# A change to a kernel

A Trainium2 kernel in raw Bass. Each change is traced through the code before it is run; then its result is given, and at the end why.

## The inputs

From the reference program:

~~~python
kernel_name = 'mk_adaln_d1_jaxref_r8_0d29f3'
_drawn_inputs = setup_inputs
def setup_inputs(seed: int=0):
    np.random.seed(seed)
    _w = jnp.asarray
    def _L0_attn_setup():
        import jax, jax.numpy as jnp
        import numpy as np
        EPS = 1.1920929e-07
        def _rms(x):
            return x * jax.lax.rsqrt(jnp.mean(x * x, axis=-1, keepdims=True) + EPS)
        key = jax.random.key(seed)
        k0, k1, k2, k3 = jax.random.split(key, 4)
        B, S, D, DFF = (4, 256, 256, 1024)
        x = jax.random.normal(k0, (B, S, D), dtype=jnp.float32)
        w_qkv = jax.random.normal(k1, (3 * D, D), dtype=jnp.float32) * 0.02
        w_swiglu = jax.random.normal(k2, (2 * DFF, D), dtype=jnp.float32) * 0.02
        w_out = jax.random.normal(k3, (D, DFF), dtype=jnp.float32) * 0.02
        return {'x': x, 'w_qkv': w_qkv, 'w_swiglu': w_swiglu, 'w_out': w_out}
    _L0_attn_in = _L0_attn_setup()
    def _L0_ffn_setup():
        import jax, jax.numpy as jnp
        import numpy as np
        DIM_IN = 256
        DIM_HIDDEN = 1024
        key = jax.random.key(seed)
        k_x, k_g, k_u, k_d = jax.random.split(key, 4)
        s_in = 1.0 / np.sqrt(DIM_IN)
        s_hid = 1.0 / np.sqrt(DIM_HIDDEN)
        x = jax.random.normal(k_x, (4, 256, DIM_IN), dtype=jnp.float32)
        w_gate = jax.random.uniform(k_g, (DIM_HIDDEN, DIM_IN), jnp.float32, -s_in, s_in)
        w_up = jax.random.uniform(k_u, (DIM_HIDDEN, DIM_IN), jnp.float32, -s_in, s_in)
        w_down = jax.random.uniform(k_d, (DIM_IN, DIM_HIDDEN), jnp.float32, -s_hid, s_hid)
        return {'x': x, 'w_gate': w_gate, 'w_up': w_up, 'w_down': w_down}
    _L0_ffn_in = _L0_ffn_setup()
    _L0_c = _w((lambda *s: np.random.randn(*s).astype(np.float32) * 0.05)(1, 256))
    _L0_wmod = _w((lambda *s: np.random.randn(*s).astype(np.float32) * 0.05)(256, 6 * 256) * 256 ** (-0.5))
    _d = {'L0_attn_x': _L0_attn_in['x'], 'L0_attn_w_qkv': _L0_attn_in['w_qkv'], 'L0_attn_w_swiglu': _L0_attn_in['w_swiglu'], 'L0_attn_w_out': _L0_attn_in['w_out'], 'L0_ffn_w_gate': _L0_ffn_in['w_gate'], 'L0_ffn_w_up': _L0_ffn_in['w_up'], 'L0_ffn_w_down': _L0_ffn_in['w_down'], 'L0_c': _L0_c, 'L0_wmod': _L0_wmod}
    _x0 = _d['L0_attn_x']
    _d['L0_attn_x'] = jax.random.normal(jax.random.fold_in(jax.random.key(seed), 1), (1, 2048, 256), dtype=_x0.dtype)
    del _x0
    return _d
def setup_inputs(seed=0):
    import zlib
    import numpy as np
    out = dict(_drawn_inputs(seed))
    spreads = {}
    factors = {'L0_attn_w_qkv': 8.0,
     'L0_attn_w_swiglu': 8.0,
     'L0_attn_w_out': 8.0,
     'L0_ffn_w_gate': 8.0,
     'L0_ffn_w_up': 8.0,
     'L0_ffn_w_down': 8.0}
    for name, (base, spread) in spreads.items():
        noise = np.random.default_rng([zlib.crc32(name.encode()), seed]).standard_normal(out[name].shape)
        drawn = base * np.exp(spread * noise) if base else spread * noise
        out[name] = jnp.asarray(drawn.astype(out[name].dtype))
    for name, factor in factors.items():
        out[name] = (out[name] * factor).astype(out[name].dtype)
    return out
~~~

## The kernel

This version passes the check below. Parts that the changes do not touch are left out, as marked.

~~~python
import concourse.bass as bass
from concourse import mybir
from contextlib import ExitStack
P = 128
S, D, F = 2048, 256, 1024
CH = 512
NC = S // CH
TT = CH // P
KD = D // P
J = F // P
LN_EPS = 1e-05
RMS_EPS = 1.1920929e-07
CUM_EPS = 1e-06
GATE_MIN = 0.25
MIX, FFN = 0, 1
BLOCKS = [(MIX, 0)]
for _c in range(NC - 1):
    BLOCKS += [(MIX, _c + 1), (FFN, _c)]
BLOCKS.append((FFN, NC - 1))
NB = len(BLOCKS)
LAG = 2
HS_SLOTS = LAG + 1
PROJECT_IN = {1: 2, 3: 3}
SCAN_IN = {0: 1, 2: 2, 4: 3}
SCAN_AT = {0: 2, 2: 1, 4: 1}
TRANSIT = [(w, 0) for w in "hqkvs"] + [(w, 1) for w in "hqkvs"]
for _b in range(1, NB + 1):
    _mix = BLOCKS[_b - 1][0] == MIX
    if _b in PROJECT_IN:
        TRANSIT += [("back", _b - 1)] + [(w, PROJECT_IN[_b]) for w in "hqk"]
        TRANSIT += [("x", BLOCKS[_b - 1][1])] * _mix + [("v", PROJECT_IN[_b])]
    else:
        TRANSIT += [("s", SCAN_IN.get(_b))] * (_b in SCAN_IN) + [("back", _b - 1)]
        TRANSIT += [("x", BLOCKS[_b - 1][1])] * _mix
def turn(what, which):
    return TRANSIT.index((what, which))
def adaln_kernel(nc, x_d, c_d, wmod_d, wqkv_d, wmix_up_d, wmix_out_d, wffn_up_d, wffn_down_d, out_d):
    f32, f32r = mybir.dt.float32, mybir.dt.float32r
    ACT, ALU = mybir.ActivationFunctionType, mybir.AluOpType
    ctx = ExitStack()
    with ctx:
# ... lines 42 to 66 left out
        out_fm = place("out_fm", [P, KD, CH], f32)
# ... lines 68 to 71 left out
        q_fm, k_fm, v_fm = (place(n, [P, KD, CH], f32) for n in ("q_fm", "k_fm", "v_fm"))
        sq_q = place("sq_q", [P, KD, CH], f32, offset=names["hs_tok"])
# ... lines 74 to 81 left out
        mod_scale, mod_shift, gate_tok = (place(n, [P, D], f32) for n in ("mod_scale", "mod_shift", "gate_tok"))
# ... lines 83 to 102 left out
        def pb(name):
            return ctx.enter_context(nc.psum_tensor(name, [P, CH], f32))
        gate_ps = [pb(f"gate_ps{n}") for n in range(2)]
# ... lines 106 to 108 left out
        r_q = sq_q[:, 0, :]
        def k_squares(c):
            return sq_k0 if c == 0 else sq_k
        def sem(name):
            return ctx.enter_context(nc.semaphore(name))
# ... lines 114 to 119 left out
        mod_ps_ok, mod_ok, cols_ok = sem("mod_ps_ok"), sem("mod_ok"), sem("cols_ok")
# ... lines 121 to 125 left out
        resid_ok = sem("resid_ok")
        tr_full = [sem(f"tr_full{n}") for n in range(2)]
        tr_free = [sem(f"tr_free{n}") for n in range(2)]
        h_hi_ok, h_lo_ok = sem("h_hi_ok"), sem("h_lo_ok")
        sq_ok, ss_ok, qkv_ok = sem("sq_ok"), sem("ss_ok"), sem("qkv_ok")
        rk_ok, rq_ok, kn_ok, qn_ok, w_ok, e_ok = (sem(n) for n in ("rk_ok", "rq_ok", "kn_ok", "qn_ok", "w_ok", "e_ok"))
        recip_ok, y_ok, y_hi_ok, y_lo_ok = (sem(n) for n in ("recip_ok", "y_ok", "y_hi_ok", "y_lo_ok"))
        gate_full, up_full, silu_ok, hid_ok, hid_hi_ok, hid_lo_ok, down_done = (
            sem(n) for n in ("gate_full", "up_full", "silu_ok", "hid_ok", "hid_hi_ok", "hid_lo_ok", "down_done"))
        out_taken, x2_ok, stats2_ok, rstd2_ok = sem("out_taken"), sem("x2_ok"), sem("stats2_ok"), sem("rstd2_ok")
        x2_fm_ok, x2_hi_ok, x2_lo_ok = sem("x2_fm_ok"), sem("x2_hi_ok"), sem("x2_lo_ok")
        final_ok, stored = sem("final_ok"), sem("stored")
        def sums_of_squares(engine, wait_ge, link, c):
            for n, (what, sq) in enumerate((("q", sq_q), ("k", k_squares(c)))):
                for f in range(KD):
                    wait_ge(tr_free[f], turn(what, c) + 1)
                if c >= 1:
                    wait_ge(tr_full[n], turn("s", c - 1) + 1)
                link(engine.tensor_tensor(sq[:, 0, :], sq[:, 0, :], sq[:, 1, :], ALU.add))
                link(engine.tensor_scalar(ss_hi[:, n, :], sq[:, 0, :], 1.0, 0.0, ALU.mult, ALU.add))
                engine.tensor_tensor(ss_lo[:, n, :], sq[:, 0, :], ss_hi[:, n, :].bitcast(f32), ALU.subtract).then_inc(ss_ok, 1)
        def y_of(engine, wait_ge, c):
            for f in range(KD):
                wait_ge(recip_ok, KD * c + f + 1)
                engine.tensor_tensor(v_fm[:, f, :], v_fm[:, f, :], q_fm[:, f, :], ALU.mult).then_inc(y_ok, 1)
            for f in range(KD):
                wait_ge(y_hi_ok, KD * c + f + 1)
                engine.tensor_tensor(y_lo[:, f, :], v_fm[:, f, :], y_hi[:, f, :].bitcast(f32), ALU.subtract).then_inc(y_lo_ok, 1)
        block = ctx.enter_context(nc.Block())
        @block.sync
        def _(sp):
# ... lines 157 to 163 left out
            for n in range(2):
                sp.dma_start(up_raw[MIX][:, n * half:(n + 1) * half], wmix_up_d[:, n * half:(n + 1) * half]).then_inc(up_in[MIX], 16)
            sp.dma_start(down_raw[MIX][:, :, :], wmix_out_d).then_inc(down_in[MIX], 16)
            sp.dma_start(tok[:, 1], tok_v[:, 1]).then_inc(tok_in[1], 16)
            for n in range(2):
# ... lines 169 to 173 left out
            for c in range(NC):
                for f in range(2):
                    sp.wait_ge(tr_free[f], turn("back", BLOCKS.index((FFN, c))) + 1)
                    sp.dma_start(out_v[:, c, 2 * f:2 * f + 2], tok[:, c, 2 * f:2 * f + 2]).then_inc(stored, 16)
            sp.wait_ge(stored, 16 * 2 * NC)
        @block.tensor
        def _(pe):
            def modulation():
                pe.wait_ge(wide_ok, KD)
                pe.wait_ge(wmod_in[0], 16)
                for k in range(KD):
                    last = nc.tensor.matmul(gate_ps[0][:, :], silu_c_wide[:, k, :], wmod[:, k, 0:2 * D], start=k == 0, stop=k == KD - 1)
                last.then_inc(mod_ps_ok, 1)
            def modulation_rest():
                pe.wait_ge(wmod_in[1], 16)
                for k in range(KD):
                    last = nc.tensor.matmul(gate_ps[1][:, 0:D], silu_c_wide[:, k, :], wmod[:, k, 2 * D:3 * D], start=k == 0, stop=k == KD - 1)
                last.then_inc(mod_ps_ok, 1)
                for m in range(2, 6):
                    for f in range(KD):
                        for k in range(KD):
                            col = m * D + f * P
                            last = nc.tensor.matmul(up_ps[0][:, m * KD + f:m * KD + f + 1], wmod[:, k, col:col + P],
                                                    silu_c[:, k:k + 1], start=k == 0, stop=k == KD - 1)
                last.then_inc(mod_ps_ok, 1)
            def transit_transpose(what, which, src):
                n = turn(what, which)
                for f in range(KD):
                    if n >= 1:
                        pe.wait_ge(tr_free[f], n)
                    for t in range(TT):
                        last = nc.tensor.transpose(tr_ps[f][:, t * P:(t + 1) * P], src[:, t, f * P:(f + 1) * P], ident[:, :])
                    last.then_inc(tr_full[f], 1)
            def transit_h(c):
                pe.wait_ge(hs_ok, c + 1)
                transit_transpose("h", c, hs_tok)
            def transit_x(c):
                pe.wait_ge(x2_ok, c + 1)
                transit_transpose("x", c, x2_tok)
            def transit_back(b):
                n = turn("back", b)
                pe.wait_ge(out_taken, KD * (b + 1))
                for g in range(2):
                    pe.wait_ge(tr_free[g], n)
                    for u in range(2):
                        for f in range(KD):
                            col = (u * KD + f) * P
                            tt = 2 * g + u
                            last = nc.tensor.transpose(tr_ps[g][:, col:col + P], out_fm[:, f, tt * P:(tt + 1) * P], ident[:, :])
                    last.then_inc(tr_full[g], 1)
            def project(what, c):
                part = "qkv".index(what)
                n = turn(what, c)
                if what == "q":
                    for f in range(KD):
                        pe.wait_ge(tr_free[f], turn("h", c) + 1)
                if c == 0:
                    pe.wait_ge(wqkv_lo_ok, part + 1)
                for f in range(KD):
                    pe.wait_ge(tr_free[f], n)
                    cols_f = slice(f * P, (f + 1) * P)
                    for k in range(KD):
                        nc.tensor.matmul(tr_ps[f][:, :], wqkv_hi[:, part, k, cols_f], h_hi[:, k, :], start=k == 0, stop=False)
                        nc.tensor.matmul(tr_ps[f][:, :], wqkv_hi[:, part, k, cols_f], h_lo[:, k, :], start=False, stop=False)
                        last = nc.tensor.matmul(tr_ps[f][:, :], wqkv_lo[:, part, k, cols_f], h_hi[:, k, :], start=False, stop=k == KD - 1)
                    last.then_inc(tr_full[f], 1)
            def sums(c):
                n = turn("s", c)
                for f in range(2):
                    pe.wait_ge(ss_ok, 2 * c + f + 1)
                    pe.wait_ge(tr_free[f], n)
                    nc.tensor.matmul(tr_ps[f][:, :], ones_r[:, :], ss_hi[:, f, :], start=True, stop=False)
                    nc.tensor.matmul(tr_ps[f][:, :], ones_r[:, :], ss_lo[:, f, :], start=False, stop=True).then_inc(tr_full[f], 1)
# ... lines 247 to 263 left out
            def down_tile(t):
                b, j = divmod(t, J)
                layer, c = BLOCKS[b]
                pe.wait_ge(hid_lo_ok, t + 1)
                if c == 0:
                    pe.wait_ge(w_lo_ok[layer], 2 * j + 2)
                if j == 0 and b >= 1:
                    pe.wait_ge(out_taken, KD * b)
                hi, lo = down_hi[layer], down_lo[layer]
                s = t % HS_SLOTS
                for f in range(KD):
                    cols_f = slice(f * P, (f + 1) * P)
                    nc.tensor.matmul(out_ps[f][:, :], hi[:, j, cols_f], hid_hi[:, s, :], start=j == 0, stop=False)
                    nc.tensor.matmul(out_ps[f][:, :], hi[:, j, cols_f], hid_lo[:, s, :], start=False, stop=False)
                    last = nc.tensor.matmul(out_ps[f][:, :], lo[:, j, cols_f], hid_hi[:, s, :], start=False, stop=j == J - 1)
                last.then_inc(down_done, 1)
            modulation()
            modulation_rest()
            pe.wait_ge(ident_ok, 1)
            transit_h(0)
            pe.wait_ge(ones_ok, 1)
            for what in "qkv":
                project(what, 0)
            sums(0)
            transit_h(1)
            pe.wait_ge(cols_ok, 1)
            for t in range(NB * J):
                b, j = divmod(t, J)
                hidden_tile(t)
                if t >= LAG:
                    down_tile(t - LAG)
                if b == 0:
                    if j < 3:
                        project("qkv"[j], 1)
                    if j == 2:
                        sums(1)
                elif b in PROJECT_IN:
                    c = PROJECT_IN[b]
                    if j == 2:
                        transit_back(b - 1)
                    if j == 3:
                        transit_h(c)
                    if j in (4, 5):
                        project("qk"[j - 4], c)
                    if j == 6 and BLOCKS[b - 1][0] == MIX:
                        transit_x(BLOCKS[b - 1][1])
                    if j == 7:
# ... lines 311 to 327 left out
        def _(act):
            def take_h(c):
                n = turn("h", c)
                for f in range(KD):
                    act.wait_ge(tr_full[f], n + 1)
                    nc.scalar.activation(h_hi[:, f, :], tr_ps[f][:, :], ACT.Copy).then_inc(h_hi_ok, 1)
            def take_squares(what, c):
                dst, sq = (q_fm, sq_q) if what == "q" else (k_fm, k_squares(c))
                n = turn(what, c)
                if c >= 1 and what == "q":
                    act.wait_ge(y_ok, KD * c)
                if c >= 1 and what == "k":
                    act.wait_ge(recip_ok, KD * c)
                    act.wait_ge(resid_ok, c + 1)
                for f in range(KD):
                    act.wait_ge(tr_full[f], n + 1)
                    nc.scalar.activation(dst[:, f, :], tr_ps[f][:, :], ACT.Copy).then_inc(qkv_ok, 1)
                    nc.scalar.activation(sq[:, f, :], tr_ps[f][:, :], ACT.Square).then_inc(tr_free[f], 1)
            def take_v(c):
                n = turn("v", c)
                if c >= 1:
                    act.wait_ge(y_lo_ok, KD * c)
                for f in range(KD):
                    act.wait_ge(tr_full[f], n + 1)
                    nc.scalar.activation(v_fm[:, f, :], tr_ps[f][:, :], ACT.Copy).then_inc(tr_free[f], 1)
            def rms_factors(c):
                n = turn("s", c)
                r_k = k_squares(c)[:, 0, :]
                for f, r in ((1, r_k), (0, r_q)):
                    act.wait_ge(tr_full[f], n + 1)
                    nc.scalar.activation(r, tr_ps[f][:, :], ACT.Ln, scale=1.0 / D, bias=eps_col[:, :]).then_inc(tr_free[f], 1)
                act.wait_ge(tr_free[1], n + 1)
                nc.scalar.activation(r_k, r_k, ACT.Exp, scale=-0.5).then_inc(rk_ok, 1)
                act.wait_ge(tr_free[0], n + 1)
                nc.scalar.activation(r_q, r_q, ACT.Exp, scale=-0.5).then_inc(rq_ok, 1)
            def exp_k(c):
                for f in range(KD):
                    act.wait_ge(kn_ok, KD * c + f + 1)
                    nc.scalar.activation(k_fm[:, f, :], k_fm[:, f, :], ACT.Exp).then_inc(w_ok, 1)
            def exp_q(c):
                for f in range(KD):
                    act.wait_ge(qn_ok, KD * c + f + 1)
                    nc.scalar.activation(q_fm[:, f, :], q_fm[:, f, :], ACT.Exp, scale=-1.0).then_inc(e_ok, 1)
            def y_high(c):
                if c >= 1:
                    act.wait_ge(up_full, J * (BLOCKS.index((MIX, c - 1)) + 1))
                for f in range(KD):
                    act.wait_ge(y_ok, KD * c + f + 1)
                    nc.scalar.activation(y_hi[:, f, :], v_fm[:, f, :], ACT.Copy).then_inc(y_hi_ok, 1)
            def h_squares(c):
                act.wait_ge(h_ok, c + 1)
                if c >= 1:
                    act.wait_ge(qn_ok, KD * c)
                for t in range(TT):
                    last = nc.scalar.activation(hs_tok[:, t, :], h_tok[:, t, :], ACT.Square, accum_out=h_sum[:, t:t + 1])
                last.then_inc(h_sum_ok, 1)
            def take_out(b):
                layer, c = BLOCKS[b]
                if b >= 1:
                    act.wait_ge(tr_full[1], turn("back", b - 1) + 1)
                    if BLOCKS[b - 1][0] == MIX:
                        act.wait_ge(x2_lo_ok, KD * (BLOCKS[b - 1][1] + 1))
# ... lines 390 to 393 left out
            def take_x(c):
                n = turn("x", c)
                for f in range(KD):
                    act.wait_ge(tr_full[f], n + 1)
                    nc.scalar.activation(x2_fm[:, f, :], tr_ps[f][:, :], ACT.Identity, scale=cols[:, 4, f:f + 1],
                                         bias=cols[:, 3, f:f + 1]).then_inc(tr_free[f], 1)
                if c >= 1:
                    act.wait_ge(up_full, J * (BLOCKS.index((FFN, c - 1)) + 1))
                for f in range(KD):
                    act.wait_ge(tr_free[f], n + 1)
                    nc.scalar.activation(x2_hi[:, f, :], x2_fm[:, f, :], ACT.Copy).then_inc(x2_hi_ok, 1)
            def split_hi(layer, j):
                nc.scalar.activation(up_hi[layer][:, j], up_raw[layer][:, j], ACT.Copy).then_inc(w_hi_ok[layer], 1)
                nc.scalar.activation(down_hi[layer][:, j], down_raw[layer][:, j], ACT.Copy).then_inc(w_hi_ok[layer], 1)
            def silu_tile(t):
                act.wait_ge(gate_full, t + 1)
                if t >= 2:
                    act.wait_ge(hid_lo_ok, t - 1)
                nc.scalar.activation(hid[:, t % 2, :], gate_ps[t % 2][:, :], ACT.Silu).then_inc(silu_ok, 1)
            def hi_tile(t):
                act.wait_ge(hid_ok, t + 1)
                if t >= HS_SLOTS:
                    act.wait_ge(down_done, t - HS_SLOTS + 1)
                nc.scalar.activation(hid_hi[:, t % HS_SLOTS, :], hid[:, t % 2, :], ACT.Copy).then_inc(hid_hi_ok, 1)
            act.wait_ge(c_in, 16)
            nc.scalar.activation(silu_c[:, :], c_sb[:, :], ACT.Silu).then_inc(silu_c_ok, 1)
            act.wait_ge(consts, 1)
            h_squares(0)
            act.wait_ge(wqkv_in, 16)
            for part in range(3):
                nc.scalar.activation(wqkv_hi[:, part], wqkv_raw[:, part], ACT.Copy).then_inc(wqkv_hi_ok, 1)
            take_h(0)
            take_squares("q", 0)
            take_squares("k", 0)
            take_v(0)
            rms_factors(0)
            exp_k(0)
            exp_q(0)
            act.wait_ge(up_in[MIX], 32)
            act.wait_ge(down_in[MIX], 16)
            for j in range(J):
                split_hi(MIX, j)
            h_squares(1)
            take_h(1)
            y_high(0)
            act.wait_ge(cols_ok, 1)
            for t in range(NB * J + 1):
                b, j = divmod(t, J)
# ... lines 442 to 444 left out
                    hi_tile(t - 1)
                if b == NB:
                    break
                if b in SCAN_IN:
                    if j == SCAN_AT[b]:
                        rms_factors(SCAN_IN[b])
                    if j == SCAN_AT[b] + 1:
                        exp_k(SCAN_IN[b])
                    if j == SCAN_AT[b] + 2:
                        exp_q(SCAN_IN[b])
                    if j == 7:
                        y_high(SCAN_IN[b])
                if b == 0:
                    if j in (0, 1):
                        take_squares("qk"[j], 1)
                    if j == 1:
                        take_v(1)
                    continue
                if j == 0 and b - 1 in SCAN_IN and b >= 2:
                    take_x(BLOCKS[b - 2][1])
# ... lines 465 to 471 left out
                if b in PROJECT_IN:
# ... lines 473 to 475 left out
                    if j == 3:
                        take_h(c)
                    if j in (4, 5):
                        take_squares("qk"[j - 4], c)
                    if j == 7:
                        take_v(c)
                if b not in SCAN_IN and j == 6 and BLOCKS[b - 1][0] == MIX:
# ... lines 483 to 485 left out
        def _(dve):
            steps = [0]
            def link(ins):
                steps[0] += 1
                ins.then_inc(dve_step, 1)
                dve.wait_ge(dve_step, steps[0])
            def token_stats(src, st, mv, done):
                for t in range(TT):
                    last = nc.vector.bn_stats(st[:, t, :], src[:, t, :])
                link(last)
                for t in range(TT):
                    last = nc.vector.bn_aggr(mv[:, t, :], st[:, t, :])
                last.then_inc(done, 1)
            def normalise(dst, src, mv, rs, rs_ok, n, done):
                dve.wait_ge(rs_ok, n)
                for t in range(TT):
                    last = nc.vector.tensor_scalar(dst[:, t, :], src[:, t, :], mv[:, t, 0:1], rs[:, t:t + 1], ALU.subtract, ALU.mult)
                last.then_inc(done, 1)
            def ln1(c):
                dve.wait_ge(tok_in[c], 16)
                if c >= 1:
                    dve.wait_ge(kn_ok, KD * c)
                token_stats(tok[:, c], stats, mean_var, stats_ok)
                normalise(h_tok, tok[:, c], mean_var, rstd, rstd_ok, c + 1, norm_ok)
            def take_h(c):
                for f in range(KD):
                    dve.wait_ge(h_hi_ok, KD * c + f + 1)
                    nc.vector.tensor_tensor(h_lo[:, f, :], tr_ps[f][:, :], h_hi[:, f, :].bitcast(f32), ALU.subtract).then_inc(tr_free[f], 1)
            def k_norm(c):
                dve.wait_ge(rk_ok, c + 1)
                r_k = k_squares(c)[:, 0, :]
                for f in range(KD):
                    nc.vector.tensor_tensor(k_fm[:, f, :], k_fm[:, f, :], r_k, ALU.mult).then_inc(kn_ok, 1)
            def scan(c, f):
                dve.wait_ge(w_ok, KD * c + f + 1)
                link(nc.vector.tensor_tensor(v_fm[:, f, :], v_fm[:, f, :], k_fm[:, f, :], ALU.mult))
                link(nc.vector.tensor_tensor_scan(k_fm[:, f, :], one_col[:, :].to_broadcast([P, CH]), k_fm[:, f, :],
                                                  carry[:, 0, f:f + 1], ALU.mult, ALU.add))
                link(nc.vector.tensor_tensor_scan(v_fm[:, f, :], one_col[:, :].to_broadcast([P, CH]), v_fm[:, f, :],
                                                  carry[:, 1, f:f + 1], ALU.mult, ALU.add))
                nc.vector.tensor_copy(carry[:, 0, f:f + 1], k_fm[:, f, CH - 1:CH])
                link(nc.vector.tensor_copy(carry[:, 1, f:f + 1], v_fm[:, f, CH - 1:CH]))
            def denominator(c, f):
                dve.wait_ge(e_ok, KD * c + f + 1)
                link(nc.vector.scalar_tensor_tensor(out=q_fm[:, f, :], in0=q_fm[:, f, :], scalar=1.0, in1=k_fm[:, f, :],
                                                    op0=ALU.add, op1=ALU.mult))
                nc.vector.reciprocal(q_fm[:, f, :], q_fm[:, f, :]).then_inc(recip_ok, 1)
            def take_back(b):
                layer, c = BLOCKS[b]
                n = turn("back", b)
                if layer == MIX:
                    dve.wait_ge(resid_ok, c + 1)
                for g in range(2):
                    dve.wait_ge(tr_full[g], n + 1)
                    rows = tok[:, c, 2 * g:2 * g + 2, :].rearrange("p t d -> p (t d)")
                    nc.vector.tensor_tensor(rows, tr_ps[g][:, :], rows, ALU.add).then_inc(tr_free[g], 1)
                if layer == FFN:
                    return
                for g in range(2):
                    dve.wait_ge(tr_free[g], n + 1)
                token_stats(tok[:, c], stats2, mean_var2, stats2_ok)
                if c >= 1:
                    for f in range(KD):
                        dve.wait_ge(tr_full[f], turn("x", c - 1) + 1)
                normalise(x2_tok, tok[:, c], mean_var2, rstd2, rstd2_ok, c + 1, x2_ok)
            def take_x(c):
                for f in range(KD):
                    dve.wait_ge(x2_hi_ok, KD * c + f + 1)
                    nc.vector.tensor_tensor(x2_lo[:, f, :], x2_fm[:, f, :], x2_hi[:, f, :].bitcast(f32), ALU.subtract).then_inc(x2_lo_ok, 1)
# ... lines 555 to 573 left out
            token_stats(tok[:, 0], stats, mean_var, stats_ok)
            dve.wait_ge(mod_ps_ok, 1)
            nc.vector.tensor_copy(mod_shift[:, :], gate_ps[0][:, 0:D])
            link(nc.vector.tensor_scalar(mod_scale[:, :], gate_ps[0][:, D:2 * D], 1.0, None, ALU.add))
            normalise(h_tok, tok[:, 0], mean_var, rstd, rstd_ok, 1, norm_ok)
            dve.wait_ge(norm_ok, 1)
            wide = mod_scale[:, :].unsqueeze(1).to_broadcast([P, TT, D])
            link(nc.vector.tensor_tensor(h_tok[:, :, :], h_tok[:, :, :], wide, ALU.mult))
            wide = mod_shift[:, :].unsqueeze(1).to_broadcast([P, TT, D])
            nc.vector.tensor_tensor(h_tok[:, :, :], h_tok[:, :, :], wide, ALU.add).then_inc(h_ok, 1)
            dve.wait_ge(h_rms_ok, 1)
            for t in range(TT):
                last = nc.vector.tensor_scalar(hs_tok[:, t, :], h_tok[:, t, :], h_rms[:, t:t + 1], None, ALU.mult)
            last.then_inc(hs_ok, 1)
            for part in range(3):
                dve.wait_ge(wqkv_hi_ok, part + 1)
                nc.vector.tensor_tensor(wqkv_lo[:, part], wqkv_raw[:, part], wqkv_hi[:, part].bitcast(f32), ALU.subtract).then_inc(wqkv_lo_ok, 1)
            def gate_of(dst, src, tmp):
                link(nc.vector.tensor_scalar(tmp, src, 0.0, 2.0, ALU.is_ge, ALU.mult))
                link(nc.vector.tensor_scalar(dst, src, GATE_MIN, None, ALU.max))
                link(nc.vector.scalar_tensor_tensor(out=dst, in0=src, scalar=-1.0, in1=dst, op0=ALU.mult, op1=ALU.max))
                return nc.vector.scalar_tensor_tensor(out=dst, in0=tmp, scalar=-1.0, in1=dst, op0=ALU.add, op1=ALU.mult)
            dve.wait_ge(mod_ps_ok, 2)
            gate_of(gate_tok[:, :], gate_ps[1][:, 0:D], q_fm[:, 0, 0:D]).then_inc(mod_ok, 1)
            dve.wait_ge(mod_ps_ok, 3)
            col_ps = up_ps[0][:, 0:6 * KD].rearrange("p (m f) -> p m f", f=KD)
            link(gate_of(cols[:, 2, :], col_ps[:, 2, :], col_t[:, 0, :]))
            link(gate_of(cols[:, 5, :], col_ps[:, 5, :], col_t[:, 1, :]))
            nc.vector.tensor_copy(cols[:, 3, :], col_ps[:, 3, :])
            nc.vector.tensor_scalar(cols[:, 4, :], col_ps[:, 4, :], 1.0, None, ALU.add).then_inc(cols_ok, 1)
            take_h(0)
            sums_of_squares(nc.vector, dve.wait_ge, link, 0)
            k_norm(0)
            for f in range(KD):
                scan(0, f)
            for f in range(KD):
                denominator(0, f)
            ln1(1)
            y_of(nc.vector, dve.wait_ge, 0)
            take_h(1)
            for t in range(NB * J + 1):
                b, j = divmod(t, J)
                if t < NB * J:
# ... lines 617 to 620 left out
                    break
                if b in SCAN_IN:
                    c = SCAN_IN[b]
                    if b == 0 and j == 1:
                        sums_of_squares(nc.vector, dve.wait_ge, link, c)
                    if j == SCAN_AT[b]:
                        k_norm(c)
                    for f in range(KD):
                        if j == SCAN_AT[b] + 1 + f:
                            scan(c, f)
                        if j == SCAN_AT[b] + 3 + f:
                            denominator(c, f)
                if b == 0:
                    continue
                if j == 0 and b - 1 in SCAN_IN and b >= 2:
                    take_x(BLOCKS[b - 2][1])
# ... lines 637 to 647 left out
        def _(pool):
            steps = [0]
            def link(ins):
                steps[0] += 1
                ins.then_inc(pool_step, 1)
                pool.wait_ge(pool_step, steps[0])
# ... lines 654 to 656 left out
            def token_rstd(c):
                pool.wait_ge(stats_ok, c + 1)
                power_of(rstd[:, :], mean_var[:, :, 1], 1.0, LN_EPS, rstd_ok)
            def token_rstd2(c):
                pool.wait_ge(stats2_ok, c + 1)
                power_of(rstd2[:, :], mean_var2[:, :, 1], 1.0, LN_EPS, rstd2_ok)
            def token_rms(c):
                pool.wait_ge(h_sum_ok, c + 1)
                power_of(h_rms[:, :], h_sum[:, :], 1.0 / D, RMS_EPS, h_rms_ok)
            def modulate(c):
                pool.wait_ge(norm_ok, c + 1)
                wide = mod_scale[:, :].unsqueeze(1).to_broadcast([P, TT, D])
                link(nc.gpsimd.tensor_tensor(h_tok[:, :, :], h_tok[:, :, :], wide, ALU.mult))
                wide = mod_shift[:, :].unsqueeze(1).to_broadcast([P, TT, D])
                nc.gpsimd.tensor_tensor(h_tok[:, :, :], h_tok[:, :, :], wide, ALU.add).then_inc(h_ok, 1)
            def scale_by_rms(c):
                pool.wait_ge(h_rms_ok, c + 1)
                for t in range(TT):
                    last = nc.gpsimd.tensor_scalar(hs_tok[:, t, :], h_tok[:, t, :], h_rms[:, t:t + 1], 0.0, ALU.mult, ALU.add)
                last.then_inc(hs_ok, 1)
            def residual(c):
                pool.wait_ge(mod_ok, 1)
                pool.wait_ge(hs_ok, c + 1)
                wide = gate_tok[:, :].unsqueeze(1).to_broadcast([P, TT, D])
                link(nc.gpsimd.tensor_tensor(h_tok[:, :, :], h_tok[:, :, :], wide, ALU.mult))
                nc.gpsimd.tensor_tensor(tok[:, c], tok[:, c], h_tok[:, :, :], ALU.add).then_inc(resid_ok, 1)
            def q_norm(c):
                pool.wait_ge(rq_ok, c + 1)
                for f in range(KD):
                    nc.gpsimd.tensor_tensor(q_fm[:, f, :], q_fm[:, f, :], r_q, ALU.mult).then_inc(qn_ok, 1)
            def split_lo(layer, j):
                pool.wait_ge(w_hi_ok[layer], 2 * j + 2)
                for hi, lo, raw in ((up_hi, up_lo, up_raw), (down_hi, down_lo, down_raw)):
                    nc.gpsimd.tensor_tensor(lo[layer][:, j], raw[layer][:, j], hi[layer][:, j].bitcast(f32), ALU.subtract).then_inc(w_lo_ok[layer], 1)
            link(nc.gpsimd.memset(ident[:, :], 0.0))
            nc.gpsimd.affine_select(out=ident[:, :], in_=ident[:, :], compare_op=ALU.not_equal, fill=1.0, base=0,
                                    pattern=[[-1, P]], channel_multiplier=1).then_inc(ident_ok, 1)
            pool.wait_ge(consts, 1)
            token_rstd(0)
            token_rms(0)
            residual(0)
            q_norm(0)
            for j in range(J):
                split_lo(MIX, j)
            token_rstd(1)
            modulate(1)
            token_rms(1)
            scale_by_rms(1)
            residual(1)
            for b in range(NB):
                if b in PROJECT_IN:
                    c = PROJECT_IN[b]
# ... lines 709 to 715 left out
                    if b == 1:
                        for j in range(4):
                            split_lo(FFN, j)
                    sums_of_squares(nc.gpsimd, pool.wait_ge, link, c)
                    if b == 1:
                        for j in range(4, J):
                            split_lo(FFN, j)
                elif b in SCAN_IN:
                    q_norm(SCAN_IN[b])
                    y_of(nc.gpsimd, pool.wait_ge, SCAN_IN[b])
                if b not in PROJECT_IN and b >= 1 and BLOCKS[b - 1][0] == MIX:
                    token_rstd2(BLOCKS[b - 1][1])
def kernel(L0_attn_x, L0_attn_w_qkv, L0_attn_w_swiglu, L0_attn_w_out, L0_ffn_w_gate, L0_ffn_w_up, L0_ffn_w_down, L0_c, L0_wmod):
    import numpy as np
    import concourse.bacc as bacc
    from concourse.bass_utils import run_bass_kernel_spmd
    def lay(a, shape, order):
        return np.ascontiguousarray(np.asarray(a).reshape(shape).transpose(order))
    arrays = {
        "x": np.ascontiguousarray(L0_attn_x),
        "c": lay(L0_c, (KD, P), (1, 0)),
        "wmod": lay(L0_wmod, (KD, P, 6 * D), (1, 0, 2)),
        "wqkv": lay(L0_attn_w_qkv, (3, D, KD, P), (3, 0, 2, 1)),
        "wmix_up": lay(L0_attn_w_swiglu, (2, J, P, KD, P), (4, 1, 3, 0, 2)),
        "wmix_out": lay(L0_attn_w_out, (D, J, P), (2, 1, 0)),
        "wffn_up": lay(np.stack([np.asarray(L0_ffn_w_up), np.asarray(L0_ffn_w_gate)]), (2, J, P, KD, P), (4, 1, 3, 0, 2)),
        "wffn_down": lay(L0_ffn_w_down, (D, J, P), (2, 1, 0)),
    }
    nc = bacc.Bacc("TRN2", target_bir_lowering=False, num_devices=1)
    f32 = mybir.dt.float32
    ins = [nc.dram_tensor(n, a.shape, f32, kind="ExternalInput").ap() for n, a in arrays.items()]
    out = nc.dram_tensor("out", (1, S, D), f32, kind="ExternalOutput").ap()
    adaln_kernel(nc, *ins, out)
    return run_bass_kernel_spmd(nc, [arrays], core_ids=[0]).results[0]["out"]
~~~

## The check

Each version is built for the chip and then run in the instruction-level simulator with its race detector on. The run must end, and the outputs must be finite and agree with the reference within bounds. A version can fail by a data race, a semaphore race, a deadlock, NaN or inf, wrong values, a read of memory that it has not written, or a refusal by the build. The simulator fills memory that was never written with NaN and refuses most reads of bytes that still belong to an earlier tile.

## Change 1, to the kernel above

~~~diff
--- before.py
+++ after.py
@@ -18,20 +18,22 @@
     BLOCKS += [(MIX, _c + 1), (FFN, _c)]
 BLOCKS.append((FFN, NC - 1))
 NB = len(BLOCKS)
+LN_EXP, SILU = "natural_log_exp_and_others", "silu_and_others"
 LAG = 2
 HS_SLOTS = LAG + 1
 PROJECT_IN = {1: 2, 3: 3}
 SCAN_IN = {0: 1, 2: 2, 4: 3}
-SCAN_AT = {0: 2, 2: 1, 4: 1}
-TRANSIT = [(w, 0) for w in "hqkvs"] + [(w, 1) for w in "hqkvs"]
+SCAN_AT = {0: 3, 2: 1, 4: 1}
+TRANSIT = [(w, 0) for w in "hkqvs"] + [(w, 1) for w in "hkqvs"]
 for _b in range(1, NB + 1):
     _mix = BLOCKS[_b - 1][0] == MIX
     if _b in PROJECT_IN:
-        TRANSIT += [("back", _b - 1)] + [(w, PROJECT_IN[_b]) for w in "hqk"]
+        TRANSIT += [("back", _b - 1)] + [(w, PROJECT_IN[_b]) for w in "hkq"]
         TRANSIT += [("x", BLOCKS[_b - 1][1])] * _mix + [("v", PROJECT_IN[_b])]
     else:
         TRANSIT += [("s", SCAN_IN.get(_b))] * (_b in SCAN_IN) + [("back", _b - 1)]
         TRANSIT += [("x", BLOCKS[_b - 1][1])] * _mix
+PARTS = "kqv"
 def turn(what, which):
     return TRANSIT.index((what, which))
 def adaln_kernel(nc, x_d, c_d, wmod_d, wqkv_d, wmix_up_d, wmix_out_d, wffn_up_d, wffn_down_d, out_d):
@@ -129,14 +131,15 @@
         h_hi_ok, h_lo_ok = sem("h_hi_ok"), sem("h_lo_ok")
         sq_ok, ss_ok, qkv_ok = sem("sq_ok"), sem("ss_ok"), sem("qkv_ok")
         rk_ok, rq_ok, kn_ok, qn_ok, w_ok, e_ok = (sem(n) for n in ("rk_ok", "rq_ok", "kn_ok", "qn_ok", "w_ok", "e_ok"))
-        recip_ok, y_ok, y_hi_ok, y_lo_ok = (sem(n) for n in ("recip_ok", "y_ok", "y_hi_ok", "y_lo_ok"))
+        den_ok, ln_ok, guess_ok = sem("den_ok"), sem("ln_ok"), sem("guess_ok")
+        y_ok, y_hi_ok, y_lo_ok = (sem(n) for n in ("y_ok", "y_hi_ok", "y_lo_ok"))
         gate_full, up_full, silu_ok, hid_ok, hid_hi_ok, hid_lo_ok, down_done = (
             sem(n) for n in ("gate_full", "up_full", "silu_ok", "hid_ok", "hid_hi_ok", "hid_lo_ok", "down_done"))
         out_taken, x2_ok, stats2_ok, rstd2_ok = sem("out_taken"), sem("x2_ok"), sem("stats2_ok"), sem("rstd2_ok")
         x2_fm_ok, x2_hi_ok, x2_lo_ok = sem("x2_fm_ok"), sem("x2_hi_ok"), sem("x2_lo_ok")
         final_ok, stored = sem("final_ok"), sem("stored")
         def sums_of_squares(engine, wait_ge, link, c):
-            for n, (what, sq) in enumerate((("q", sq_q), ("k", k_squares(c)))):
+            for n, (what, sq) in enumerate((("k", k_squares(c)), ("q", sq_q))):
                 for f in range(KD):
                     wait_ge(tr_free[f], turn(what, c) + 1)
                 if c >= 1:
@@ -144,10 +147,9 @@
                 link(engine.tensor_tensor(sq[:, 0, :], sq[:, 0, :], sq[:, 1, :], ALU.add))
                 link(engine.tensor_scalar(ss_hi[:, n, :], sq[:, 0, :], 1.0, 0.0, ALU.mult, ALU.add))
                 engine.tensor_tensor(ss_lo[:, n, :], sq[:, 0, :], ss_hi[:, n, :].bitcast(f32), ALU.subtract).then_inc(ss_ok, 1)
-        def y_of(engine, wait_ge, c):
-            for f in range(KD):
-                wait_ge(recip_ok, KD * c + f + 1)
-                engine.tensor_tensor(v_fm[:, f, :], v_fm[:, f, :], q_fm[:, f, :], ALU.mult).then_inc(y_ok, 1)
+        def y_low(engine, wait_ge, c):
+            if c >= 1:
+                wait_ge(up_full, J * (BLOCKS.index((MIX, c - 1)) + 1))
             for f in range(KD):
                 wait_ge(y_hi_ok, KD * c + f + 1)
                 engine.tensor_tensor(y_lo[:, f, :], v_fm[:, f, :], y_hi[:, f, :].bitcast(f32), ALU.subtract).then_inc(y_lo_ok, 1)
@@ -184,11 +186,12 @@
                 for k in range(KD):
                     last = nc.tensor.matmul(gate_ps[0][:, :], silu_c_wide[:, k, :], wmod[:, k, 0:2 * D], start=k == 0, stop=k == KD - 1)
                 last.then_inc(mod_ps_ok, 1)
-            def modulation_rest():
+            def modulation_gate():
                 pe.wait_ge(wmod_in[1], 16)
                 for k in range(KD):
                     last = nc.tensor.matmul(gate_ps[1][:, 0:D], silu_c_wide[:, k, :], wmod[:, k, 2 * D:3 * D], start=k == 0, stop=k == KD - 1)
                 last.then_inc(mod_ps_ok, 1)
+            def modulation_columns():
                 for m in range(2, 6):
                     for f in range(KD):
                         for k in range(KD):
@@ -222,9 +225,9 @@
                             last = nc.tensor.transpose(tr_ps[g][:, col:col + P], out_fm[:, f, tt * P:(tt + 1) * P], ident[:, :])
                     last.then_inc(tr_full[g], 1)
             def project(what, c):
-                part = "qkv".index(what)
+                part = PARTS.index(what)
                 n = turn(what, c)
-                if what == "q":
+                if what == "k":
                     for f in range(KD):
                         pe.wait_ge(tr_free[f], turn("h", c) + 1)
                 if c == 0:
@@ -278,14 +281,14 @@
                     last = nc.tensor.matmul(out_ps[f][:, :], lo[:, j, cols_f], hid_hi[:, s, :], start=False, stop=j == J - 1)
                 last.then_inc(down_done, 1)
             modulation()
-            modulation_rest()
             pe.wait_ge(ident_ok, 1)
             transit_h(0)
+            modulation_gate()
+            for what in "kqv":
+                project(what, 0)
             pe.wait_ge(ones_ok, 1)
-            for what in "qkv":
-                project(what, 0)
             sums(0)
-            transit_h(1)
+            modulation_columns()
             pe.wait_ge(cols_ok, 1)
             for t in range(NB * J):
                 b, j = divmod(t, J)
@@ -293,9 +296,11 @@
                 if t >= LAG:
                     down_tile(t - LAG)
                 if b == 0:
-                    if j < 3:
-                        project("qkv"[j], 1)
-                    if j == 2:
+                    if j == 0:
+                        transit_h(1)
+                    if 1 <= j < 4:
+                        project("kqv"[j - 1], 1)
+                    if j == 3:
                         sums(1)
                 elif b in PROJECT_IN:
                     c = PROJECT_IN[b]
@@ -304,7 +309,7 @@
                     if j == 3:
                         transit_h(c)
                     if j in (4, 5):
-                        project("qk"[j - 4], c)
+                        project("kq"[j - 4], c)
                     if j == 6 and BLOCKS[b - 1][0] == MIX:
                         transit_x(BLOCKS[b - 1][1])
                     if j == 7:
@@ -337,7 +342,7 @@
                 if c >= 1 and what == "q":
                     act.wait_ge(y_ok, KD * c)
                 if c >= 1 and what == "k":
-                    act.wait_ge(recip_ok, KD * c)
+                    act.wait_ge(y_ok, KD * c)
                     act.wait_ge(resid_ok, c + 1)
                 for f in range(KD):
                     act.wait_ge(tr_full[f], n + 1)
@@ -353,13 +358,11 @@
             def rms_factors(c):
                 n = turn("s", c)
                 r_k = k_squares(c)[:, 0, :]
-                for f, r in ((1, r_k), (0, r_q)):
+                for f, r, done in ((0, r_k, rk_ok), (1, r_q, rq_ok)):
                     act.wait_ge(tr_full[f], n + 1)
                     nc.scalar.activation(r, tr_ps[f][:, :], ACT.Ln, scale=1.0 / D, bias=eps_col[:, :]).then_inc(tr_free[f], 1)
-                act.wait_ge(tr_free[1], n + 1)
-                nc.scalar.activation(r_k, r_k, ACT.Exp, scale=-0.5).then_inc(rk_ok, 1)
-                act.wait_ge(tr_free[0], n + 1)
-                nc.scalar.activation(r_q, r_q, ACT.Exp, scale=-0.5).then_inc(rq_ok, 1)
+                    act.wait_ge(tr_free[f], n + 1)
+                    nc.scalar.activation(r, r, ACT.Exp, scale=-0.5).then_inc(done, 1)
             def exp_k(c):
                 for f in range(KD):
                     act.wait_ge(kn_ok, KD * c + f + 1)
@@ -368,6 +371,12 @@
                 for f in range(KD):
                     act.wait_ge(qn_ok, KD * c + f + 1)
                     nc.scalar.activation(q_fm[:, f, :], q_fm[:, f, :], ACT.Exp, scale=-1.0).then_inc(e_ok, 1)
+            def recip_guess(c):
+                for f in range(KD):
+                    act.wait_ge(den_ok, KD * c + f + 1)
+                    nc.scalar.activation(k_fm[:, f, :], q_fm[:, f, :], ACT.Ln).then_inc(ln_ok, 1)
+                    act.wait_ge(ln_ok, KD * c + f + 1)
+                    nc.scalar.activation(k_fm[:, f, :], k_fm[:, f, :], ACT.Exp, scale=-1.0).then_inc(guess_ok, 1)
             def y_high(c):
                 if c >= 1:
                     act.wait_ge(up_full, J * (BLOCKS.index((MIX, c - 1)) + 1))
@@ -417,25 +426,29 @@
                 nc.scalar.activation(hid_hi[:, t % HS_SLOTS, :], hid[:, t % 2, :], ACT.Copy).then_inc(hid_hi_ok, 1)
             act.wait_ge(c_in, 16)
             nc.scalar.activation(silu_c[:, :], c_sb[:, :], ACT.Silu).then_inc(silu_c_ok, 1)
+            nc.scalar.preload_act_table_set(LN_EXP)
             act.wait_ge(consts, 1)
             h_squares(0)
             act.wait_ge(wqkv_in, 16)
             for part in range(3):
                 nc.scalar.activation(wqkv_hi[:, part], wqkv_raw[:, part], ACT.Copy).then_inc(wqkv_hi_ok, 1)
             take_h(0)
+            take_squares("k", 0)
             take_squares("q", 0)
-            take_squares("k", 0)
             take_v(0)
             rms_factors(0)
             exp_k(0)
             exp_q(0)
             act.wait_ge(up_in[MIX], 32)
             act.wait_ge(down_in[MIX], 16)
-            for j in range(J):
+            for j in range(J // 2):
+                split_hi(MIX, j)
+            recip_guess(0)
+            nc.scalar.preload_act_table_set(SILU)
+            y_high(0)
+            for j in range(J // 2, J):
                 split_hi(MIX, j)
             h_squares(1)
-            take_h(1)
-            y_high(0)
             act.wait_ge(cols_ok, 1)
             for t in range(NB * J + 1):
                 b, j = divmod(t, J)
@@ -445,20 +458,29 @@
                     hi_tile(t - 1)
                 if b == NB:
                     break
+                if b == 0:
+                    if j == 0:
+                        take_h(1)
+                    if j in (1, 2):
+                        take_squares("kq"[j - 1], 1)
+                    if j == 3:
+                        take_v(1)
                 if b in SCAN_IN:
                     if j == SCAN_AT[b]:
+                        nc.scalar.preload_act_table_set(LN_EXP)
                         rms_factors(SCAN_IN[b])
                     if j == SCAN_AT[b] + 1:
+                        nc.scalar.preload_act_table_set(LN_EXP)
                         exp_k(SCAN_IN[b])
-                    if j == SCAN_AT[b] + 2:
                         exp_q(SCAN_IN[b])
-                    if j == 7:
+                    if j == SCAN_AT[b] + 3:
+                        nc.scalar.preload_act_table_set(LN_EXP)
+                        recip_guess(SCAN_IN[b])
+                    if j in (SCAN_AT[b], SCAN_AT[b] + 1, SCAN_AT[b] + 3):
+                        nc.scalar.preload_act_table_set(SILU)
+                    if j == (7 if b == 0 else 6):
                         y_high(SCAN_IN[b])
                 if b == 0:
-                    if j in (0, 1):
-                        take_squares("qk"[j], 1)
-                    if j == 1:
-                        take_v(1)
                     continue
                 if j == 0 and b - 1 in SCAN_IN and b >= 2:
                     take_x(BLOCKS[b - 2][1])
@@ -476,7 +498,7 @@
                     if j == 3:
                         take_h(c)
                     if j in (4, 5):
-                        take_squares("qk"[j - 4], c)
+                        take_squares("kq"[j - 4], c)
                     if j == 7:
                         take_v(c)
                 if b not in SCAN_IN and j == 6 and BLOCKS[b - 1][0] == MIX:
@@ -505,6 +527,7 @@
                 dve.wait_ge(tok_in[c], 16)
                 if c >= 1:
                     dve.wait_ge(kn_ok, KD * c)
+                    dve.wait_ge(resid_ok, c)
                 token_stats(tok[:, c], stats, mean_var, stats_ok)
                 normalise(h_tok, tok[:, c], mean_var, rstd, rstd_ok, c + 1, norm_ok)
             def take_h(c):
@@ -527,9 +550,15 @@
                 link(nc.vector.tensor_copy(carry[:, 1, f:f + 1], v_fm[:, f, CH - 1:CH]))
             def denominator(c, f):
                 dve.wait_ge(e_ok, KD * c + f + 1)
-                link(nc.vector.scalar_tensor_tensor(out=q_fm[:, f, :], in0=q_fm[:, f, :], scalar=1.0, in1=k_fm[:, f, :],
+                nc.vector.scalar_tensor_tensor(out=q_fm[:, f, :], in0=q_fm[:, f, :], scalar=1.0, in1=k_fm[:, f, :],
+                                               op0=ALU.add, op1=ALU.mult).then_inc(den_ok, 1)
+            def reciprocal(c, f):
+                dve.wait_ge(guess_ok, KD * c + f + 1)
+                link(nc.vector.tensor_tensor(q_fm[:, f, :], q_fm[:, f, :], k_fm[:, f, :], ALU.mult))
+                link(nc.vector.scalar_tensor_tensor(out=q_fm[:, f, :], in0=q_fm[:, f, :], scalar=-2.0, in1=k_fm[:, f, :],
                                                     op0=ALU.add, op1=ALU.mult))
-                nc.vector.reciprocal(q_fm[:, f, :], q_fm[:, f, :]).then_inc(recip_ok, 1)
+                nc.vector.scalar_tensor_tensor(out=v_fm[:, f, :], in0=v_fm[:, f, :], scalar=-1.0, in1=q_fm[:, f, :],
+                                               op0=ALU.mult, op1=ALU.mult).then_inc(y_ok, 1)
             def take_back(b):
                 layer, c = BLOCKS[b]
                 n = turn("back", b)
@@ -588,29 +617,29 @@
             for part in range(3):
                 dve.wait_ge(wqkv_hi_ok, part + 1)
                 nc.vector.tensor_tensor(wqkv_lo[:, part], wqkv_raw[:, part], wqkv_hi[:, part].bitcast(f32), ALU.subtract).then_inc(wqkv_lo_ok, 1)
+            take_h(0)
             def gate_of(dst, src, tmp):
                 link(nc.vector.tensor_scalar(tmp, src, 0.0, 2.0, ALU.is_ge, ALU.mult))
                 link(nc.vector.tensor_scalar(dst, src, GATE_MIN, None, ALU.max))
                 link(nc.vector.scalar_tensor_tensor(out=dst, in0=src, scalar=-1.0, in1=dst, op0=ALU.mult, op1=ALU.max))
                 return nc.vector.scalar_tensor_tensor(out=dst, in0=tmp, scalar=-1.0, in1=dst, op0=ALU.add, op1=ALU.mult)
             dve.wait_ge(mod_ps_ok, 2)
-            gate_of(gate_tok[:, :], gate_ps[1][:, 0:D], q_fm[:, 0, 0:D]).then_inc(mod_ok, 1)
+            gate_of(gate_tok[:, :], gate_ps[1][:, 0:D], out_fm[:, 0, 0:D]).then_inc(mod_ok, 1)
+            sums_of_squares(nc.vector, dve.wait_ge, link, 0)
+            k_norm(0)
+            ln1(1)
             dve.wait_ge(mod_ps_ok, 3)
             col_ps = up_ps[0][:, 0:6 * KD].rearrange("p (m f) -> p m f", f=KD)
             link(gate_of(cols[:, 2, :], col_ps[:, 2, :], col_t[:, 0, :]))
             link(gate_of(cols[:, 5, :], col_ps[:, 5, :], col_t[:, 1, :]))
             nc.vector.tensor_copy(cols[:, 3, :], col_ps[:, 3, :])
             nc.vector.tensor_scalar(cols[:, 4, :], col_ps[:, 4, :], 1.0, None, ALU.add).then_inc(cols_ok, 1)
-            take_h(0)
-            sums_of_squares(nc.vector, dve.wait_ge, link, 0)
-            k_norm(0)
             for f in range(KD):
                 scan(0, f)
+                denominator(0, f)
             for f in range(KD):
-                denominator(0, f)
-            ln1(1)
-            y_of(nc.vector, dve.wait_ge, 0)
-            take_h(1)
+                reciprocal(0, f)
+            y_low(nc.vector, dve.wait_ge, 0)
             for t in range(NB * J + 1):
                 b, j = divmod(t, J)
                 if t < NB * J:
@@ -621,15 +650,18 @@
                     break
                 if b in SCAN_IN:
                     c = SCAN_IN[b]
-                    if b == 0 and j == 1:
+                    if b == 0 and j == 0:
+                        take_h(c)
+                    if b == 0 and j == 2:
                         sums_of_squares(nc.vector, dve.wait_ge, link, c)
                     if j == SCAN_AT[b]:
                         k_norm(c)
                     for f in range(KD):
                         if j == SCAN_AT[b] + 1 + f:
                             scan(c, f)
-                        if j == SCAN_AT[b] + 3 + f:
                             denominator(c, f)
+                        if j == SCAN_AT[b] + 3:
+                            reciprocal(c, f)
                 if b == 0:
                     continue
                 if j == 0 and b - 1 in SCAN_IN and b >= 2:
@@ -696,12 +728,16 @@
             token_rms(0)
             residual(0)
             q_norm(0)
-            for j in range(J):
+            for j in range(2):
                 split_lo(MIX, j)
             token_rstd(1)
+            for j in range(2, 4):
+                split_lo(MIX, j)
             modulate(1)
             token_rms(1)
             scale_by_rms(1)
+            for j in range(4, J):
+                split_lo(MIX, j)
             residual(1)
             for b in range(NB):
                 if b in PROJECT_IN:
@@ -722,7 +758,7 @@
                             split_lo(FFN, j)
                 elif b in SCAN_IN:
                     q_norm(SCAN_IN[b])
-                    y_of(nc.gpsimd, pool.wait_ge, SCAN_IN[b])
+                    y_low(nc.gpsimd, pool.wait_ge, SCAN_IN[b])
                 if b not in PROJECT_IN and b >= 1 and BLOCKS[b - 1][0] == MIX:
                     token_rstd2(BLOCKS[b - 1][1])
 def kernel(L0_attn_x, L0_attn_w_qkv, L0_attn_w_swiglu, L0_attn_w_out, L0_ffn_w_gate, L0_ffn_w_up, L0_ffn_w_down, L0_c, L0_wmod):
@@ -735,7 +771,7 @@
         "x": np.ascontiguousarray(L0_attn_x),
         "c": lay(L0_c, (KD, P), (1, 0)),
         "wmod": lay(L0_wmod, (KD, P, 6 * D), (1, 0, 2)),
-        "wqkv": lay(L0_attn_w_qkv, (3, D, KD, P), (3, 0, 2, 1)),
+        "wqkv": lay(np.asarray(L0_attn_w_qkv).reshape(3, D, D)[[1, 0, 2]], (3, D, KD, P), (3, 0, 2, 1)),
         "wmix_up": lay(L0_attn_w_swiglu, (2, J, P, KD, P), (4, 1, 3, 0, 2)),
         "wmix_out": lay(L0_attn_w_out, (D, J, P), (2, 1, 0)),
         "wffn_up": lay(np.stack([np.asarray(L0_ffn_w_up), np.asarray(L0_ffn_w_gate)]), (2, J, P, KD, P), (4, 1, 3, 0, 2)),
~~~

### Trace

1. The hunks in order.
 - Constants: `LN_EXP`, `SILU`; `SCAN_AT[0]` 2→3; `TRANSIT` order h,k,q,v,s; `PARTS = "kqv"`.
 - Semaphores: `recip_ok` out, `den_ok`, `ln_ok`, `guess_ok` in.
 - `sums_of_squares`: k in slot 0, q in slot 1 of `ss_hi`/`ss_lo`.
 - `y_of` becomes `y_low`, with an `up_full` wait; the multiply moves to DVE.
 - PE: modulation split in two; `gate_ps[1]`, `up_ps[0]`, `mod_ps_ok`; `transit_h(1)` moves into t=0, projections to j=1..3, `sums(1)` to j=3.
 - ACT: the k guard becomes `y_ok`; `rms_factors` order and banks; `recip_guess` on `k_fm`; table preloads; startup and block 0 order.
 - DVE: `ln1` waits `resid_ok`; `denominator`, new `reciprocal`; gate scratch in `out_fm`; startup order.
 - Pool: `split_lo` spread around chunk 1; `y_low`.
 - Host: `wqkv` reordered `[1, 0, 2]`.

2. Weights and banks. Host parts are now k,q,v and `PARTS.index` gives k=0, q=1, v=2. `sums` puts `ss_hi[:, 0]` (k) in `tr_ps[0]`, and `rms_factors` pairs `(0, r_k, rk_ok), (1, r_q, rq_ok)`. The labels agree. Turns are h0=0, k0=1, q0=2, v0=3, s0=4, h1=5, k1=6, q1=7, v1=8, s1=9.

3. Reciprocal arithmetic. With d in `q_fm` and g=exp(-ln d) in `k_fm`: q=d·g, then q=(q−2)·g=−(2−dg)g, then v=(v·−1)·q = v(2−dg)g. That is one Newton step, sign correct. d=(1+exp(-q))·cumsum(exp k) is positive, so Ln gets a legal argument. The Trainium skill's ScalarE page gives Exp an error of some hundred ULP; the step squares a relative error near 1e-5, so values hold.

4. Does the guess overwrite `k_fm` too early? `scan` copies the carry from `k_fm`, a later linked copy completes, then `denominator` reads `k_fm` and increments `den_ok`. ACT waits `den_ok >= KD * c + f + 1` before Ln writes `k_fm`. Exp in place follows the wait on `ln_ok`. DVE reads it after `guess_ok`. The first multiply's read of `q_fm` has no link to `denominator`, but `guess_ok` descends from `den_ok`. Ordered.

5. Reuse for the next chunk. For c=1 both q and k wait `y_ok >= 2`; that increment sits on the last product, after the linked reads of `k_fm` and together with the read of `q_fm`. `take_v(1)` waits `y_lo_ok >= 2`, which follows the read of `v_fm` by `y_low` and, through `y_hi_ok`, by `y_high`. For the squares, k waits `resid_ok >= 2`; q writes the bytes of `hs_tok` only after `tr_full` of q1, later on PE than the h transposes. Closed.

6. Startup, can it lock? PE: modulation (1), `transit_h(0)`, gate (2), k,q,v, `sums(0)`, columns (3). DVE runs `take_h(0)` before waiting `mod_ps_ok >= 2`, so `project("k", 0)` gets `tr_free >= 1`. DVE then does the gate, the sums (`ss_ok` 1,2), `k_norm(0)`, `ln1(1)`. `ln1(1)` needs `resid_ok >= 1` (Pool, after `mod_ok`) and `rstd_ok >= 2`. Pool reaches `token_rstd(1)` after `q_norm(0)` and two `split_lo`, needing `rq_ok` and `w_hi_ok >= 4`. ACT supplies `rq_ok` in `rms_factors(0)`, and `w_hi_ok` after `exp_k(0)` and `exp_q(0)`, which need only `kn_ok` and `qn_ok`. No cycle.

7. Second half of startup. ACT after four `split_hi` waits `den_ok`; DVE gives it after `mod_ps_ok >= 3`, and PE reaches the columns without further DVE help than `ss_ok`. `y_high(0)` waits `y_ok`, `y_low(0)` waits `y_hi_ok`. ACT's `h_squares(1)` needs `h_ok >= 2`; Pool's `modulate(1)` needs `w_hi_ok >= 8` (already met by j=0..3) and `norm_ok >= 2`. Pool's split of 4..7 needs 16, which ACT gives before the loop. Closed.

8. Block 0 by hand. t=0: PE `transit_h(1)` waits `hs_ok >= 2` and `tr_free >= 5`; ACT and DVE `take_h(1)` raise it to 6. t=1: project k waits 6; ACT makes 7. t=2: project q waits 7; ACT makes 8; DVE's sums wait 7 then 8. t=3: project v waits 8, ACT `take_v(1)` makes 9, then `sums(1)` waits `ss_ok >= 4` and 9, and ACT `rms_factors(1)` waits `tr_full >= 10`. DVE at t=3 runs `k_norm(1)`. t=4: exps, `scan(1,0)`, `denominator(1,0)`. t=5: the f=1 pair, `den_ok` 4. t=6: guess and reciprocal. t=7: `y_high(1)` waits `up_full >= 8`, which hidden tile 7 completes. Every partner is at the same or an earlier t. The bodies of `hidden_tile`, `mul_tile`, `lo_tile` are left out, so their internal waits are not checked.

9. Middle and last scans. b=2: rms at j=1, exps j=2, f pairs j=2 and 3, reciprocals j=4, `y_high(2)` at j=6 with `up_full >= 16`. b=4: `up_full >= 32`. Each is past before its block reaches j=6, and the next blocks 3 and 5 use the result. In b=1 and b=3 k moves to j=4 with a `resid_ok` wait of 3 or 4; Pool's residual depends on `hs_ok`, already needed at j=3. The order inside Pool's left-out lines is not shown.

10. `ln1(1)` earlier: does it destroy `h_tok` under `residual(0)`? The added `dve.wait_ge(resid_ok, c)` waits 1. `kn_ok >= 2` covers `r_k`. `rstd` is rewritten by Pool only after `stats_ok` 2, later than DVE's first normalise. `hs_tok` as `r_q` is guarded by `qn_ok >= 2` in `h_squares(1)`.

11. Gate scratch. With `q_fm` the scratch would race `take_squares("q", 0)`, because `take_h(0)` is now earlier. It moved to `out_fm[:, 0, 0:D]`. The first known writer, `take_out(0)`, follows ACT's `wait_ge(cols_ok, 1)`, and `cols_ok` is later on DVE. Is anything else placed over `out_fm`, such as `sq_k0`, which ACT writes in this very window? The placement lines are left out, so this stays open. The same holds for anything laid over `wmod`, read longer now by the columns.

12. PSUM: `gate_ps[1]` and `up_ps[0]` are read by DVE after `mod_ps_ok` 2 and 3, and hidden tiles start after PE's `cols_ok` wait. No bank is shared at once.

13. Tables. Each LN_EXP preload in the loop is followed by a SILU preload in the same trip, before the next `silu_tile`. At startup the Ln and Exp uses lie between the two. The Trainium skill says cheap functions such as copy are in every set and that one set holds exp and ln. Whether the builder accepts the call cannot be read here.

14. Weighing. No printed wait is missing or circular, and the arithmetic is right. The riskiest new access is ACT's overwrite of `k_fm` in `recip_guess`, closed by `act.wait_ge(den_ok, KD * c + f + 1)`. The unresolved risk is a race through an overlay on `out_fm` or `wmod`. The forecast is a pass.

Verdict before the run: it passes the check (chance of passing: 68 in 100).

### Result

The version passed the check.

## Why change 1 passed

A near version deadlocked:

~~~text
DeadlockException: Deadlock detected!
simulate(): machine quiescent with 18 timeline(s) still parked — deadlock:
  core 0 I-129: parked on SemWait { wait: SyncWait { sync_type: semaphore, id: 139, ant_name: Some("tr_free0"), wait_mode: sem_ge_imm, wait_value: Some(20), wait_reg: None }, receive_overhead_ns: 0 }
  core 0 I-2071: parked on SemWait { wait: SyncWait { sync_type: semaphore, id: 137, ant_name: Some("tr_full0"), wait_mode: sem_ge_imm, wait_value: Some(10), wait_reg: None }, receive_overhead_ns: 8 }
[cut]
~~~

From that version to this one:

~~~diff
--- before.py
+++ after.py
@@ -459,4 +459,11 @@
                 if b == NB:
                     break
+                if b == 0:
+                    if j == 0:
+                        take_h(1)
+                    if j in (1, 2):
+                        take_squares("kq"[j - 1], 1)
+                    if j == 3:
+                        take_v(1)
                 if b in SCAN_IN:
                     if j == SCAN_AT[b]:
@@ -475,10 +482,4 @@
                         y_high(SCAN_IN[b])
                 if b == 0:
-                    if j == 0:
-                        take_h(1)
-                    if j in (1, 2):
-                        take_squares("kq"[j - 1], 1)
-                    if j == 3:
-                        take_v(1)
                     continue
                 if j == 0 and b - 1 in SCAN_IN and b >= 2:
~~~

The easiest break is on ACT in block 0 at j = 3. That trip holds both `take_v(1)` and, because the change sets `SCAN_AT[0]` to 3, `rms_factors(1)`. The turns are v1 = 8 and s1 = 9. PE's `sums(1)` waits `tr_free[0] >= 9`, and only `take_v(1)` raises it from 8 to 9. `rms_factors(1)` waits `tr_full[0] >= 10`, which only `sums(1)` supplies. ACT takes its waits in program order, so `if j == 3: take_v(1)` has to stand above `if b in SCAN_IN:`. The passing version places it there.

The near version had it below. ACT then waited for the sums while holding back the drain that the sums needed. The message shows `tr_full0` parked at 10, which is that ACT wait. The `tr_free0` wait at 20 fits sync's first store, since `turn("back", 2) + 1` is 20, and is a consequence. PE's wait at 9 is likely among the cut lines. The kernel before the change also had the takes below the scan code. It was protected by trips: `take_v(1)` ran at j = 1 and `rms_factors(1)` at j = 2.

The rule comes from the code: on one queue, the drain of a turn precedes the wait for the next turn.

On a chip. No chip run of this version is shown, and a pass in the simulator leaves that open.

The trace in hindsight. The forecast was right. Step 8 decided it: "ACT `take_v(1)` makes 9, then `sums(1)` waits `ss_ok >= 4` and 9, and ACT `rms_factors(1)` waits `tr_full >= 10`". Those values recount correctly. It did not quote the textual order inside trip 3 that makes this possible, and step 14 named the `k_fm` overwrite as the riskiest access instead. Step 11's doubt about overlays on `out_fm` and `wmod`, step 10's "covers `r_k`" and step 8's unchecked tile bodies rested on left-out lines. The pass settles these, and step 13's doubt about the preload call, for the build and the simulator only.

To carry over. When a change moves two calls of one in-order engine into the same loop trip, check that the call draining a shared bank's turn stands above the call waiting for the next turn. Count the semaphore across both engines inside that trip.
